# A change to a kernel

A Trainium2 kernel in raw Bass. Each change is traced through the code before it is run; then its result is given, and at the end why.

## The reference

~~~python
import numpy as np
import jax
import jax.numpy as jnp
def _softmax(x, axis=-1):
    return jax.nn.softmax(x, axis=axis)
def _gelu(x):
    return jax.nn.gelu(x, approximate=True)
def _silu(x):
    return jax.nn.silu(x)
def _sigmoid(x):
    return jax.nn.sigmoid(x)
def _layernorm(x, axis=-1, eps=1e-05):
    m = jnp.mean(x, axis=axis, keepdims=True)
    v = jnp.var(x, axis=axis, keepdims=True)
    return (x - m) / jnp.sqrt(v + eps)
def _scatter_add(tgt, idx, src, axis=0):
    return tgt.at[idx].add(src)
def _segment_sum(src, seg, n):
    return jax.ops.segment_sum(src, seg, n)
kernel_name = 'mk_gnn_resnorm_d2_gnn_r64_06a3cc'
def setup_inputs(seed: int=0):
    np.random.seed(seed)
    _w = jnp.asarray
    def _rec_inputs():
        import jax
        import jax.numpy as jnp
        _gk = jax.random.key(seed)
        x = -0.0008691 + 1 * jax.random.normal(jax.random.fold_in(_gk, 1), (100000, 128), jnp.float32)
        src = jax.random.randint(jax.random.fold_in(_gk, 2), (25000,), 0, 100000, jnp.int32)
        dst = jnp.minimum((100000 * jax.random.uniform(jax.random.fold_in(_gk, 3), (25000,)) ** 2.0).astype(jnp.int32), 99999)
        _o = jnp.argsort(dst, stable=True)
        src = src[_o]
        dst = dst[_o]
        return (x, src, dst)
    x, src, dst = _rec_inputs()
    def _L0_gnn_setup():
        import jax, jax.numpy as jnp
        import numpy as np
        N_ATOMS = 10000
        N_EDGES = 10000
        IN_F = 128
        OUT_F = 128
        key = jax.random.key(seed)
        k1, k2, k3, k4, k5, k6 = jax.random.split(key, 6)
        atom_features = jax.random.normal(k1, (N_ATOMS, IN_F), dtype=jnp.float32)
        edge_indices = jax.random.randint(k2, (2, N_EDGES), 0, N_ATOMS, dtype=jnp.int64)
        bm_lim = 1.0 / np.sqrt(IN_F * 2)
        bu_lim = 1.0 / np.sqrt(IN_F + OUT_F)
        W_msg = jax.random.uniform(k3, (IN_F * 2, OUT_F), jnp.float32, -bm_lim, bm_lim)
        b_msg = jax.random.uniform(k4, (OUT_F,), jnp.float32, -bm_lim, bm_lim)
        W_upd = jax.random.uniform(k5, (IN_F + OUT_F, OUT_F), jnp.float32, -bu_lim, bu_lim)
        b_upd = jax.random.uniform(k6, (OUT_F,), jnp.float32, -bu_lim, bu_lim)
        return {'atom_features': atom_features, 'edge_indices': edge_indices, 'W_msg': W_msg, 'b_msg': b_msg, 'W_upd': W_upd, 'b_upd': b_upd}
    _L0_gnn_all = _L0_gnn_setup()
    _L0_gnn_in = {k: v for k, v in _L0_gnn_all.items() if k in ('W_msg', 'b_msg', 'W_upd', 'b_upd')}
    del _L0_gnn_all
    def _L1_gnn_setup():
        import jax, jax.numpy as jnp
        import numpy as np
        N = 50000
        E = 25000
        IN = 128
        OUT = 128
        H = 4
        HD = OUT // H
        key = jax.random.key(seed)
        k1, k2, k3, k4, k5 = jax.random.split(key, 5)
        x = jax.random.normal(k1, (N, IN), dtype=jnp.float32)
        edge_index = jax.random.randint(k2, (2, E), 0, N, dtype=jnp.int64)
        W = jax.random.normal(k3, (OUT, IN), dtype=jnp.float32) * (1.0 / np.sqrt(IN))
        att_src = jax.random.normal(k4, (1, H, HD), dtype=jnp.float32) * 0.1
        att_dst = jax.random.normal(k5, (1, H, HD), dtype=jnp.float32) * 0.1
        return {'x': x, 'edge_index': edge_index, 'W': W, 'att_src': att_src, 'att_dst': att_dst}
    _L1_gnn_all = _L1_gnn_setup()
    _L1_gnn_in = {k: v for k, v in _L1_gnn_all.items() if k in ('W', 'att_src', 'att_dst')}
    del _L1_gnn_all
    return {'x': x, 'src': src, 'dst': dst, 'L0_gnn_W_msg': _L0_gnn_in['W_msg'], 'L0_gnn_b_msg': _L0_gnn_in['b_msg'], 'L0_gnn_W_upd': _L0_gnn_in['W_upd'], 'L0_gnn_b_upd': _L0_gnn_in['b_upd'], 'L1_gnn_W': _L1_gnn_in['W'], 'L1_gnn_att_src': _L1_gnn_in['att_src'], 'L1_gnn_att_dst': _L1_gnn_in['att_dst']}
def reference(x, src, dst, L0_gnn_W_msg, L0_gnn_b_msg, L0_gnn_W_upd, L0_gnn_b_upd, L1_gnn_W, L1_gnn_att_src, L1_gnn_att_dst):
    import jax
    import jax.numpy as jnp
    def _L0_gnn_ref(atom_features, edge_indices, W_msg, b_msg, W_upd, b_upd):
        import jax, jax.numpy as jnp
        import numpy as np
        N_ATOMS = 10000
        N_EDGES = 10000
        IN_F = 128
        OUT_F = 128
        src, dst = (edge_indices[0], edge_indices[1])
        edge_in = jnp.concatenate([atom_features[src], atom_features[dst]], axis=-1)
        messages = edge_in @ W_msg + b_msg
        agg = jax.ops.segment_sum(messages, dst, num_segments=atom_features.shape[0])
        upd_in = jnp.concatenate([atom_features, agg], axis=-1)
        return upd_in @ W_upd + b_upd
    def _L1_gnn_ref(x, edge_index, W, att_src, att_dst):
        import jax, jax.numpy as jnp
        import numpy as np
        N = 50000
        E = 25000
        IN = 128
        OUT = 128
        H = 4
        HD = OUT // H
        n = x.shape[0]
        loops = jnp.arange(n, dtype=edge_index.dtype)
        ei = jnp.concatenate([edge_index, jnp.stack([loops, loops])], axis=1)
        src, dst = (ei[0], ei[1])
        h = (x @ W.T).reshape(n, H, HD)
        a_src = jnp.sum(h * att_src, axis=-1)
        a_dst = jnp.sum(h * att_dst, axis=-1)
        alpha = a_src[src] + a_dst[dst]
        alpha = jax.nn.leaky_relu(alpha, negative_slope=0.2)
        m = jax.ops.segment_max(alpha, dst, num_segments=n)
        e = jnp.exp(alpha - m[dst])
        s = jax.ops.segment_sum(e, dst, num_segments=n)
        e = e / s[dst]
        msg = h[src] * (e[:, :, None] + 1.0)
        out = jax.ops.segment_sum(msg, dst, num_segments=n)
        return out.reshape(n, -1)
    edge_index = jnp.stack([src, dst])
    x = _layernorm(x + _L0_gnn_ref(x, edge_index, L0_gnn_W_msg, L0_gnn_b_msg, L0_gnn_W_upd, L0_gnn_b_upd), axis=-1)
    x = _layernorm(x + _L1_gnn_ref(x, edge_index, L1_gnn_W, L1_gnn_att_src, L1_gnn_att_dst), axis=-1)
    return x
_drawn_inputs = setup_inputs
def setup_inputs(seed=0):
    import zlib
    import numpy as np
    out = dict(_drawn_inputs(seed))
    spreads = {}
    factors = {'L0_gnn_b_msg': 8.0, 'L1_gnn_att_dst': 4.43}
    for name, (base, spread) in spreads.items():
        noise = np.random.default_rng([zlib.crc32(name.encode()), seed]).standard_normal(out[name].shape)
        drawn = base * np.exp(spread * noise) if base else spread * noise
        out[name] = jnp.asarray(drawn.astype(out[name].dtype))
    for name, factor in factors.items():
        out[name] = (out[name] * factor).astype(out[name].dtype)
    return out
~~~

## The kernel

This version passes the check below. Parts that the changes do not touch are left out, as marked.

~~~python
from contextlib import ExitStack
import numpy as np
import concourse.bass as bass
from concourse import mybir
F32, BF16, I32 = mybir.dt.float32, mybir.dt.bfloat16, mybir.dt.int32
ALU = mybir.AluOpType
ACT = mybir.ActivationFunctionType
AX = mybir.AxisListType
P = 128
EPS = 1e-5
ROOT_EPS = EPS ** 0.5
SLOPE = 0.2
# ... lines 13 to 21 left out
def build(nc, x, src, dst, w_msg, b_msg, w_upd, b_upd, w_att, att_src, att_dst, out, delta_table, src_rows, node_rows):
    N, D = x.shape
    E = src.shape[0]
    H, HD = att_src.shape[1], att_src.shape[2]
    T = -(-E // P)
    ST = 4
    NV = T // ST
# ... lines 29 to 31 left out
    SUMF = HD // 2
# ... lines 33 to 40 left out
    assert D == P and T == NV * ST and NV == LOOPS * BODY + 1 and N == FULL * GROUP + TAIL * J
    assert NG - C1 == 4 and T * P - E < T
    EDGES_LAST = E - (P - 1) * T
    HA = D + H
# ... lines 45 to 55 left out
    with ExitStack() as ctx:
        def sb(name, shape, dt=F32):
            return ctx.enter_context(nc.sbuf_tensor(name, shape, dt))
# ... lines 59 to 62 left out
        bank = ctx.enter_context(nc.psum_tensor("bank", [P, 8, 512], F32))
        rows = sb("rows", [P, T, D])
        src_i = sb("src_i", [P, T], I32)
        dst_i = sb("dst_i", [P, T], I32)
        dst_read = sb("dst_read", [P, T], I32)
        dst_write = sb("dst_write", [P, T], I32)
        next_first = sb("next_first", [P, 1], I32)
        same = sb("same", [P, T])
        is_last = sb("is_last", [P, T])
        not_last = sb("not_last", [P, T])
        in_first = sb("in_first", [P, T])
        in_tail = sb("in_tail", [P, T])
        deg = sb("deg", [P, T])
        ones_t = sb("ones_t", [P, T])
        ends = sb("ends", [P, 2])
        heads_all = sb("heads_all", [P, 8 * H, T])
        node_a = heads_all[:, 0:2 * H, :]
        edge_a, hA, hB, hC, hD, hE = [heads_all[:, k * H:(k + 1) * H, :] for k in range(2, 8)]
        carry4 = sb("carry4", [P, H])
        carry_row = sb("carry_row", [P, D])
        carry_deg = sb("carry_deg", [P, 1])
        carry_from = sb("carry_from", [P, P])
        back_from = sb("back_from", [P, P])
        ident = sb("ident", [P, P])
        ones_f = sb("ones_f", [P, P])
        ones_b = sb("ones_b", [P, P], BF16)
        w_yz = sb("w_yz", [P, 2 * D])
        w_m1 = sb("w_m1", [P, D])
# ... lines 91 to 97 stand in the diff
        q_z = sb("q_z", [P, 2, 2])
        root_z = sb("root_z", [P, 2, 2])
        s_z = sb("s_z", [P, 2, 2])
        eps_col = sb("eps_col", [P, 2])
        junk = sb("junk", [P, D])
        squares = sb("squares", [P, 2, 2, 2 * D], BF16)
        squares_e = sb("squares_e", [P, ST, D], BF16)
        ring = sb("ring", [P, 4, ST * D])
        e_t = sb("e_t", [P, 2, ST * D])
        delta = sb("delta", [P, 2, ST * D])
        y_src = delta
        y_e = sb("y_e", [P, 2, ST * D])
        ms_e = sb("ms_e", [P, ST])
        root_e = sb("root_e", [P, ST])
        r_e = sb("r_e", [P, ST])
        node = sb("node", [P, 2, ST * D])
        x1_t = sb("x1_t", [P, ST * D])
# ... lines 115 to 146 left out
        carry_made, carry_ready, carry_done = sem("carry_made"), sem("carry_ready"), sem("carry_done")
        dst_landed = sems("dst_landed", 4)
        sums_made, e1_made, et_ready, e2_made = sem("sums_made"), sem("e1_made"), sem("et_ready"), sem("e2_made")
# ... lines 150 to 158 left out
        own_weighted, weighted, summed = sem("own_weighted"), sem("weighted"), sem("summed")
        tail_made, tail_carry = sem("tail_made"), sem("tail_carry")
# ... lines 161 to 167 left out
        XT_BANK, YZ_BANK = 0, 2
        def atleast(eng, s, value):
            if not isinstance(value, int) or value > 0:
# ... lines 171 to 190 left out
        def is_end(v):
            return isinstance(v, int) and v == NV - 1
# ... lines 193 to 195 left out
        def parts_of(g):
            return TAIL if isinstance(g[0], int) and g[0] == NG - 1 else P
        def dense_order(gs):
            return [(g, None if isinstance(g[0], int) and g[0] == 0 else before(g)) for g in gs]
        def fills(v, i, s):
            return v // 2 + 1 if isinstance(v, int) else i * (BODY // 2) + s // 2 + 1
        def weight_features(eng, f):
            r = rows[:, :, f:f + SUMF]
            w = hE[:, f // HD, :].rearrange("p (t u) -> p t u", u=1).to_broadcast([P, T, SUMF])
# ... lines 205 to 208 left out
        def _(sp):
# ... lines 210 to 220 left out
            for a, b in ((0, 112), (112, P - 1)):
                sp.dma_start(src_i[a:b, :], src[a * T:b * T].rearrange("(p t) -> p t", t=T)).then_inc(src_loaded, 16)
                sp.dma_start(dst_i[a:b, :], dst[a * T:b * T].rearrange("(p t) -> p t", t=T)).then_inc(dst_loaded, 16)
            tail_edges = slice((P - 1) * T, E)
            sp.dma_start(src_i[P - 1:P, 0:EDGES_LAST], src[tail_edges].rearrange("(p t) -> p t", p=1)).then_inc(src_loaded, 16)
            sp.dma_start(dst_i[P - 1:P, 0:EDGES_LAST], dst[tail_edges].rearrange("(p t) -> p t", p=1)).then_inc(dst_loaded, 16)
            with nc.allow_non_contiguous_dma(reason="the first destination of each partition"):
                sp.dma_start(next_first[0:P - 1, :], dst[T:P * T - T + 1 + 0:T].rearrange("(p t) -> p t", t=1)
                             ).then_inc(dst_loaded, 16)
            def load_x(g):
                n, u, k = g
                if not isinstance(n, int) or n >= 4:
                    sp.wait_ge(xt_made, n - 3)
                if isinstance(n, int) and n == NG - 1:
                    sp.dma_start(x_in[0:TAIL, k, :], x_tail).then_inc(x_loaded[k], 16)
                elif isinstance(n, int):
# ... lines 237 to 240 left out
            def store_out(g):
                n, u, k = g
                sp.wait_ge(out_ready, 2 * n + 2)
                if isinstance(n, int) and n == NG - 1:
                    sp.dma_start(out_tail, out_st[0:TAIL, k, :]).then_inc(out_stored[k], 16)
                elif isinstance(n, int):
# ... lines 247 to 250 left out
            def ahead(g, by=3):
                n, u, k = g
                if isinstance(n, int) and n + by >= NG:
# ... lines 254 to 261 left out
            def step_a(v, i, s, gs, first):
# ... lines 263 to 265 left out
                if isinstance(v, int) and v < BODY:
                    zero_piece(Z0 - BODY + v)
                elif not isinstance(v, int) and s > 0:
# ... lines 269 to 280 left out
            def step_b(v, i, s, gs, first):
                dense(gs)
                if not first:
# ... lines 284 to 293 left out
            def step_c(v, i, s, gs, first):
# ... lines 295 to 312 left out
        def _(pool):
# ... lines 314 to 317 left out
            pool.memset(ones_b[:, :], 1.0)
# ... lines 319 to 325 left out
            pool.affine_select(out=head_mask, in_=head_mask, compare_op=ALU.is_ge, fill=0.0, base=0,
                               pattern=[[-HD, H]], channel_multiplier=1).then_inc(pool_const, 1)
            pool.wait_ge(pool_const, 6)
            pool.affine_select(out=head_mask, in_=head_mask, compare_op=ALU.is_ge, fill=0.0, base=HD - 1,
                               pattern=[[HD, H]], channel_multiplier=-1).then_inc(pool_const, 1)
# ... lines 331 to 336 left out
            def tile_of(buf, k, j):
                return buf[:, k, j * D:(j + 1) * D]
# ... lines 339 to 382 left out
            for f in range(SUMF, D, SUMF):
# ... lines 384 to 397 left out
        def _(pe):
# ... lines 399 to 408 left out
            pe.matmul(bank[:, 1, 2 * P:3 * P], ones_f[:, :], carry_from[:, :], start=True, stop=True)
# ... lines 410 to 418 left out
            def transpose_x(g):
# ... lines 420 to 423 left out
                for j in range(J):
                    mm = pe.transpose(bank[:, XT_BANK, j * P:j * P + parts], x_in[0:parts, k, j * D:(j + 1) * D],
                                      ident[0:parts, 0:parts])
                mm.then_inc(xt_made, 1)
            def make_yz(g):
                n, u, k = g
                parts = parts_of(g)
                pe.wait_ge(xt_ready, n + 1)
                for half in range(2):
                    atleast(pe, out_ready, 2 * n + half - 1)
                    b = YZ_BANK + half
                    pe.matmul(bank[0:parts, b, :], ones_b[:, 0:parts], bias_yz[:, :], start=True, stop=True)
                    for j in range(2):
                        r = (2 * half + j) * P
                        mm = pe.matmul(bank[0:parts, b, j * 256:j * 256 + 256], x_t[:, k % 2, r:r + parts], w_yz[:, :],
                                       start=False, stop=True, skip_group_check=True)
                    mm.then_inc(yz_made, 1)
            def transpose4(b, buf):
# ... lines 442 to 455 stand in the diff
                transpose4(1, ring[:, s % 4, :]).then_inc(a1_made, 1)
            def a2(v, s):
                pe.wait_ge(at_ready, v + 1)
# ... lines 459 to 469 stand in the diff
                    transpose_x(g)
                a2(v, s)
                if not is_end(v):
                    a1(v + 1, i, s + 1)
                for g, done in dense_order(gs):
                    if done is not None:
                        make_yz(done)
            a1(0, 0, 0)
            over_steps(pe, A0, A_PER, step_a)
            def e1(v, i, s):
                pe.wait_ge(dst_landed[s % 4], 16 * ST * (i + 1 if s < 4 else i + 2))
                if isinstance(v, int) and v == 0:
                    pe.wait_ge(at_ready, NV)
                atleast(pe, et_ready, v)
                transpose4(1, ring[:, s % 4, :]).then_inc(e1_made, 1)
# ... lines 485 to 493 stand in the diff
                transpose4(4, node[:, k, :]).then_inc(e3_made, 1)
# ... lines 495 to 500 stand in the diff
                mm.then_inc(e4_made, 1)
            def step_b(v, i, s, gs, first):
                order = dense_order(gs)
                for g, done in order[0:1]:
                    transpose_x(g)
                    make_yz(done)
                if not first:
                    e3(v - 1, (s + 1) % 2)
                e2(v, s)
                for g, done in order[1:]:
                    transpose_x(g)
                    make_yz(done)
                if not is_end(v):
# ... lines 514 to 525 stand in the diff
            def soft_matmul(count, lhsT, rhs, region):
                pe.wait_ge(soft_dve, count)
                pe.matmul(region, lhsT, rhs, start=True, stop=True).then_inc(soft_pe, 1)
            pe.wait_ge(a_kept, NV)
            soft_matmul(SOFT_BACK1, back_from[:, :], hA[:, :, 0], bank[:, 6, 0:H])
            def c3(v, k):
                pe.wait_ge(y2_made, v + 1)
                atleast(pe, yt_ready, v)
                transpose4(1, y_e[:, k, :]).then_inc(c3_made, 1)
            def c4(v, k):
                pe.wait_ge(yt_ready, v + 1)
                atleast(pe, h2_made, v - 1)
                if isinstance(v, int) and v == 0:
                    pe.wait_ge(soft_dve, SOFT_BACK1 + 1)
                for j in range(ST):
                    mm = pe.matmul(bank[:, 6 - 2 * k + j // 2, (j % 2) * HA:(j % 2 + 1) * HA], e_t[:, k, j * P:(j + 1) * P],
                                   w_ha[:, 0:HA], start=True, stop=True)
                mm.then_inc(c4_made, 1)
            def step_c(v, i, s, gs, first):
                order = dense_order(gs)
                for g, done in order[0:1]:
                    transpose_x(g)
                if not first:
                    c3(v - 1, (s + 1) % 2)
                for g, done in order[0:1]:
                    make_yz(done)
                for g, done in order[1:]:
                    transpose_x(g)
                    make_yz(done)
                if not first:
                    c4(v - 1, (s + 1) % 2)
            over_steps(pe, C0, C_PER, step_c)
            make_yz(LAST_GROUP)
            c3(NV - 1, (NV - 1) % 2)
            c4(NV - 1, (NV - 1) % 2)
            pe.wait_ge(h2_made, NV)
            soft_matmul(SOFT_MAX, ones_f[:, :], rest, bank[:, 1, :])
# ... lines 563 to 570 stand in the diff
                transpose4(s % 2, x_in[:, s % 4, :]).then_inc(d_t_made, 1)
            def d_h(v, s):
                pe.wait_ge(d_t_ready, v + 1)
                atleast(pe, parts_made, v - 1)
                for j in range(ST):
                    c = slice(j * P, (j + 1) * P)
                    mm = pe.matmul(bank[:, 2 + s % 2, c], e_t[:, s % 2, c], w_h[:, :], start=True, stop=True)
                mm.then_inc(d_h_made, 1)
            def total_x1(v, s):
                atleast(pe, fin_made, v - 3)
                pe.matmul(bank[:, 4 + s % 4, :], ident[:, :], x_in[:, s % 4, :], start=True, stop=False)
            def total_terms(v, s):
                pe.wait_ge(parts_made, v + 1)
                b = 4 + s % 4
                pe.matmul(bank[:, b, :], ident[:, :], self_term[:, s % 2, :], start=False, stop=False)
                pe.matmul(bank[:, b, :], ident[:, :], edge_term[:, s % 2, :], start=False, stop=True).then_inc(total_made, 1)
            def step_d(v, i, s, gs, first):
                if not is_end(v):
                    d_transpose(v + 1, i, s + 1)
                total_x1(v, s)
# ... lines 591 to 600 stand in the diff
            def mean_square(out1, in_, squares_to):
                return nc.scalar.activation(squares_to, in_, ACT.Square, scale=float(D) ** -0.5, accum_out=out1)
            def dense_stats(g):
                n, u, k = g
                parts = parts_of(g)
                for half in range(2):
                    act.wait_ge(yz_made, 2 * n + half + 1)
                    for j in range(2):
                        last = mean_square(q_z[0:parts, half, j:j + 1], bank[0:parts, YZ_BANK + half, j * 256:j * 256 + 256],
                                           squares[0:parts, half, j, :])
                    last.then_inc(stats_done, 1)
                    act.wait_ge(stats_done, 2 * n + half + 1)
                    atleast(act, s_made, 2 * n + half - 1)
                    nc.scalar.activation(root_z[0:parts, half, :], q_z[0:parts, half, :], ACT.Sqrt,
                                         bias=eps_col[0:parts, 1:2]).then_inc(root_done, 1)
            def keep_a1(v, k):
                act.wait_ge(a1_made, v + 1)
                atleast(act, a2_made, v - 1)
                nc.scalar.copy(e_t[:, k, :], bank[:, 1, :]).then_inc(at_ready, 1)
# ... lines 620 to 624 left out
            def step_a(v, i, s, gs, first):
# ... lines 626 to 633 left out
            def keep_e1(v, k):
                act.wait_ge(e1_made, v + 1)
                if isinstance(v, int) and v < 2:
                    act.wait_ge(a2_made, NV)
                atleast(act, e2_made, v - 1)
                nc.scalar.copy(e_t[:, k, :], bank[:, 1, :]).then_inc(et_ready, 1)
# ... lines 640 to 643 left out
            def edge_squares(v, k, made, used, done):
# ... lines 645 to 650 left out
                nc.scalar.activation(root_e[:, :], ms_e[:, :], ACT.Sqrt, bias=eps_col[:, 1:2]).then_inc(done, 1)
            def step_b(v, i, s, gs, first):
# ... lines 653 to 655 left out
                if not first:
# ... lines 657 to 665 left out
            def keep_c3(v, k):
                act.wait_ge(c3_made, v + 1)
                atleast(act, c4_made, v - 1)
                nc.scalar.copy(e_t[:, k, :], bank[:, 1, :]).then_inc(yt_ready, 1)
            def step_c(v, i, s, gs, first):
                order = dense_order(gs)
                if not first:
# ... lines 673 to 682 left out
            def d_keep_t(v, s):
                act.wait_ge(d_t_made, v + 1)
                atleast(act, d_h_made, v - 1)
                nc.scalar.copy(e_t[:, s % 2, :], bank[:, s % 2, :]).then_inc(d_t_ready, 1)
            def root(v, s):
                act.wait_ge(mv_made, v + 1)
                atleast(act, rstd_made, v - 1)
                nc.scalar.activation(root_o[:, s % 2, :], mv[:, s % 2, :, 1], ACT.Sqrt, bias=eps_col[:, 0:1]
                                     ).then_inc(root_o_done, 1)
            def finish(v, i, s):
                act.wait_ge(norm_ready, v + 1)
                atleast(act, out_scattered[s % 4], 16 * ST * i)
                for j in range(ST):
                    c = slice(j * D, (j + 1) * D)
                    last = nc.scalar.activation(out_st[:, s % 4, c], bank[:, 4 + s % 4, c], ACT.Identity,
                                                bias=shift[:, s % 2, j:j + 1], scale=rstd[:, s % 2, j:j + 1])
                last.then_inc(fin_made, 1)
# ... lines 700 to 709 stand in the diff
            finish(NV - 2, (NV - 2) // 4, NV - 2)
            root(NV - 1, NV - 1)
            finish(NV - 1, (NV - 1) // 4, NV - 1)
        @block.vector
        def _(dve):
            v_ = nc.vector
            chain = {"setup": 0, "masks": 0, "soft": 0}
            def mask_step(ins):
                chain["masks"] += 1
                ins.then_inc(masks_chain, 1)
                dve.wait_ge(masks_chain, chain["masks"])
            def centre(out_, in_, k):
                mask_step(v_.tensor_reduce(means[:, k:k + 1], in_, AX.X, ALU.add))
                mask_step(v_.tensor_scalar(means[:, k:k + 1], means[:, k:k + 1], 1.0 / D, None, ALU.mult))
                return v_.tensor_scalar(out_, in_, means[:, k:k + 1], None, ALU.subtract)
            def make_masks():
                dve.wait_ge(dst_loaded, 64)
# ... lines 727 to 729 left out
                v_.tensor_tensor(same[:, 1:T], dst_i[:, 1:T], dst_i[:, 0:T - 1], ALU.is_equal)
                v_.tensor_tensor(not_last[:, 0:T - 1], dst_i[:, 0:T - 1], dst_i[:, 1:T], ALU.is_equal)
                v_.tensor_tensor(not_last[:, T - 1:T], dst_i[:, T - 1:T], next_first[:, :], ALU.is_equal)
                v_.tensor_copy(ends[:, 0:1], dst_i[:, 0:1])
                v_.tensor_scalar(dst_read[:, :], dst_i[:, :], float(N - 1), None, ALU.min)
                mask_step(v_.tensor_copy(ends[:, 1:2], dst_i[:, T - 1:T]))
# ... lines 736 to 739 left out
                v_.tensor_scalar(carry_from[:, :], ident[:, :], ends[:, 0:1], None, ALU.mult)
                v_.tensor_scalar(back_from[:, :], ident[:, :], ends[:, 1:2], None, ALU.mult)
                v_.tensor_tensor_scan(deg[:, :], same[:, :], ones_t[:, :], 0.0, ALU.mult, ALU.add).then_inc(masks_made, 1)
                dve.wait_ge(masks_made, 1)
            def make_weights():
# ... lines 745 to 747 left out
                mask_step(v_.tensor_tensor(u_x, u_x, ident[:, :], ALU.add))
                mask_step(centre(w_cx, u_x, 0))
                mask_step(centre(u_a, u_a, 1))
                mask_step(centre(b_rows, b_rows, 2))
# ... lines 752 to 758 left out
                mask_step(v_.tensor_copy(w_h[:, :], bank[:, 0, 3 * P:4 * P]))
                mask_step(v_.scalar_tensor_tensor(w_zy, w_h[:, :], 2.0, ident[:, :], ALU.mult, ALU.add))
                centre(w_zy, w_zy, 3).then_inc(setup_dve, 1)
                dve.wait_ge(setup_dve, 2)
                v_.scalar_tensor_tensor(carry_from[:, :], bank[:, 1, 2 * P:3 * P], ends[:, 1:2], upper, ALU.is_equal, ALU.mult)
                mask_step(v_.tensor_scalar(means[:, 0:1], ends[:, 0:1], 1.0, None, ALU.mult))
                v_.tensor_scalar(tr[3], upper, -1.0, 1.0, ALU.mult, ALU.add)
                mask_step(v_.tensor_scalar(junk[:, :], ident[:, :], -1.0, None, ALU.mult))
                mask_step(v_.tensor_tensor(tr[3], tr[3], junk[:, :], ALU.add))
                v_.scalar_tensor_tensor(back_from[:, :], bank[:, 1, 3 * P:4 * P], ends[:, 0:1], tr[3], ALU.is_equal, ALU.mult
                                        ).then_inc(carry_ready, 1)
                dve.wait_ge(setup_pe, 4)
                v_.tensor_scalar(w_m1[:, :], bank[:, 2, 0:P], ROOT_EPS, None, ALU.mult)
                v_.tensor_scalar(w_yc[:, D:2 * D], bank[:, 2, P:2 * P], ROOT_EPS, None, ALU.mult)
                for w in (w_yz, w_yc):
                    v_.tensor_scalar(w[:, 0:D], w_cx, ROOT_EPS, None, ALU.mult)
                v_.tensor_copy(w_yz[:, D:2 * D], bank[:, 3, 0:P])
                v_.tensor_copy(w_a[:, :], bank[:, 3, 2 * P:2 * P + 2 * H])
                v_.tensor_scalar(part[:, 0:D], b_rows, ROOT_EPS, None, ALU.mult)
                v_.tensor_copy(part[:, D:2 * D], bank[:, 3, P:2 * P])
                mask_step(v_.tensor_scalar(part[:, 2 * D:3 * D], bank[:, 2, 2 * P:3 * P], ROOT_EPS, None, ALU.mult))
                mask_step(v_.tensor_copy(piece, bias_f))
                mask_step(v_.tensor_scalar(acc_b, piece, ident[:, 0:1], None, ALU.mult))
                mask_step(v_.tensor_tensor(bias_rest, bias_f, piece, ALU.subtract))
                mask_step(v_.tensor_copy(piece, bias_rest))
# ... lines 784 to 791 stand in the diff
                last.then_inc(weights_ready, 1)
            def keep_xt(g):
                n, u, k = g
                parts = parts_of(g)
                dve.wait_ge(xt_made, n + 1)
                atleast(dve, yz_made, 2 * n - 2)
                src4 = bank[:, XT_BANK, :].rearrange("p (j r) -> p j r", j=J)[:, :, 0:parts]
                dst4 = x_t[:, k % 2, :].rearrange("p (j r) -> p j r", j=J)[:, :, 0:parts]
                v_.tensor_copy(dst4, src4).then_inc(xt_ready, 1)
            def finish_dense(g):
                n, u, k = g
                parts = parts_of(g)
                atleast(dve, out_stored[k], 16 * u)
                for half in range(2):
                    m = 2 * n + half + 1
                    dve.wait_ge(root_done, m)
                    v_.reciprocal(s_z[0:parts, half, :], root_z[0:parts, half, :]).then_inc(s_made, 1)
                    dve.wait_ge(s_made, m)
                    z2 = bank[0:parts, YZ_BANK + half, :].rearrange("p (j c) -> p j c", j=2)[:, :, D:2 * D]
                    s2 = s_z[0:parts, half, :].rearrange("p (j u) -> p j u", u=1).to_broadcast([parts, 2, D])
                    o2 = out_st[0:parts, k, half * 2 * D:(half + 1) * 2 * D].rearrange("p (j d) -> p j d", j=2)
                    v_.tensor_tensor(o2, z2, s2, ALU.mult).then_inc(out_ready, 1)
            def scan_tile(v, s, j):
                t = v * ST + j
                got = bank[:, 5 + 2 * (s % 2), j * D:(j + 1) * D]
                if isinstance(t, int) and t == 0:
                    v_.tensor_copy(rows[:, 0, :], got).then_inc(scanned, 1)
                    return
                dve.wait_ge(scanned, t)
                v_.scalar_tensor_tensor(rows[:, bass.ds(t, 1), :].rearrange("p a d -> p (a d)"),
                                        rows[:, bass.ds(t - 1, 1), :].rearrange("p a d -> p (a d)"),
                                        same[:, bass.ds(t, 1)], got, ALU.mult, ALU.add).then_inc(scanned, 1)
            def step_a(v, i, s, gs, first):
                order = dense_order(gs)
                for g, done in order:
                    keep_xt(g)
                dve.wait_ge(a2_made, v + 1)
                for j in range(ST):
                    scan_tile(v, s, j)
                for g, done in order:
                    if done is not None:
                        finish_dense(done)
# ... lines 834 to 841 stand in the diff
            def col(buf, t):
                return buf[:, bass.ds(t, 1)]
            def row(t):
                return rows[:, bass.ds(t, 1), :].rearrange("p a d -> p (a d)")
            def make_sums(v, i, s):
                k = s % 2
                atleast(dve, delta_written[k], 16 * ST * (fills(v, i, s) - 1))
                for j in range(ST):
                    t = v * ST + j
                    last = v_.scalar_tensor_tensor(delta[:, k, j * D:(j + 1) * D], carry_row[:, :], col(in_first, t), row(t),
                                                   ALU.mult, ALU.add)
                last.then_inc(sums_made, 1)
            def make_delta(v, s):
                k = s % 2
                dve.wait_ge(sums_made, v + 1)
                dve.wait_ge(e2_made, v + 1)
                for j in range(ST):
                    c = slice(j * D, (j + 1) * D)
                    last = v_.scalar_tensor_tensor(delta[:, k, c], bank[:, 6 + j // 2, (j % 2) * 2 * D + D:(j % 2 + 1) * 2 * D],
                                                   col(deg, v * ST + j), delta[:, k, c], ALU.mult, ALU.add)
# ... lines 862 to 884 left out
            def stored_before(v, i, s):
                return v // 2 if isinstance(v, int) else i * (BODY // 2) + s // 2
            def step_b(v, i, s, gs, first):
                order = dense_order(gs)
                if not first:
# ... lines 890 to 899 left out
                if not first:
# ... lines 901 to 912 left out
            def heads(buf):
                return buf[:, :, :]
            def bc(mask):
                return mask[:, :].rearrange("p (u t) -> p u t", u=1).to_broadcast([P, H, T])
            def back_scan(buf, first_value):
                for h in range(H):
                    last = v_.tensor_tensor_scan(buf[:, h, ::-1], not_last[:, ::-1], buf[:, h, ::-1], 0.0, ALU.mult, ALU.add)
                return last
            def add_carry(buf, mask, op=ALU.add):
                for h in range(H):
                    last = v_.scalar_tensor_tensor(buf[:, h, :], mask[:, :], carry4[:, h:h + 1], buf[:, h, :], ALU.mult, op)
# ... lines 924 to 938 left out
            soft(v_.tensor_tensor(heads(hE), heads(hC), pen_last.rearrange("p (u t) -> p u t", u=1).to_broadcast([P, H, T]),
# ... lines 940 to 950 left out
            def keep_h2(v, k):
                dve.wait_ge(r2_made, v + 1)
                dve.wait_ge(c4_made, v + 1)
                for j in range(ST):
                    b, c0 = 6 - 2 * k + j // 2, (j % 2) * HA
                    v_.tensor_scalar(row(v * ST + j), bank[:, b, c0:c0 + D], r_e[:, j:j + 1], None, ALU.mult)
# ... lines 957 to 975 left out
            def step_c(v, i, s, gs, first):
                order = dense_order(gs)
                third = not isinstance(v, int) or v >= 2
# ... lines 979 to 982 left out
                if not first:
# ... lines 984 to 994 left out
                if not first:
# ... lines 996 to 1008 left out
            for h in range(H):
                last = v_.tensor_scalar(rest[:, h * P:(h + 1) * P], ident[:, :], hB[:, h, T - 1:T], None, ALU.mult)
# ... lines 1011 to 1059 left out
            for f in range(0, D, SUMF):
                if f > 0:
                    dve.wait_ge(weighted, f // SUMF)
                for d in range(f, f + SUMF):
                    last = v_.tensor_tensor_scan(rows[:, :, d], same[:, :], rows[:, :, d], 0.0, ALU.mult, ALU.add)
                last.then_inc(summed, 1)
            dve.wait_ge(tail_made, 1)
            v_.tensor_copy(carry_row[:, :], bank[:, 7, 0:D]).then_inc(tail_carry, 1)
            dve.wait_ge(tail_carry, 1)
            def edge_sum(v, s):
                k = s % 2
                atleast(dve, total_made, v - 1)
                for j in range(ST):
                    t = v * ST + j
                    v_.scalar_tensor_tensor(edge_term[:, k, j * D:(j + 1) * D], carry_row[:, :], col(in_first, t), row(t),
                                            ALU.mult, ALU.add)
            def self_part(v, s):
                k = s % 2
                dve.wait_ge(d_h_made, v + 1)
                hd = bank[:, 2 + k, :].rearrange("p (j h c) -> p j h c", h=H, c=HD)
                w = hC[:, :, bass.ds(v * ST, ST)].rearrange("p h (j u) -> p j h u", u=1).to_broadcast([P, ST, H, HD])
                v_.tensor_tensor(self_term[:, k, :].rearrange("p (j h c) -> p j h c", h=H, c=HD), hd, w, ALU.mult
                                 ).then_inc(parts_made, 1)
            def norms(v, s):
                k = s % 2
                dve.wait_ge(total_made, v + 1)
                atleast(dve, norm_ready, v - 1)
                for j in range(ST):
                    last = v_.bn_stats(bn6[:, k, j, :], bank[:, 4 + s % 4, j * D:(j + 1) * D])
                last.then_inc(stats_made, 1)
                dve.wait_ge(stats_made, v + 1)
                v_.tensor_tensor(mv[:, k, :, 0], bn6[:, k, :, 1], bn6[:, k, :, 4], ALU.add)
                v_.tensor_tensor(cv_sum[:, :], bn6[:, k, :, 2], bn6[:, k, :, 5], ALU.add)
                v_.tensor_tensor(m_diff[:, :], bn6[:, k, :, 1], bn6[:, k, :, 4], ALU.subtract).then_inc(diff_made, 1)
                dve.wait_ge(diff_made, v + 1)
                v_.scalar_tensor_tensor(m_sq[:, :], m_diff[:, :], 0.25, m_diff[:, :], ALU.mult, ALU.mult).then_inc(m_sq_made, 1)
                dve.wait_ge(m_sq_made, v + 1)
                v_.scalar_tensor_tensor(mv[:, k, :, 1], cv_sum[:, :], 1.0 / D, m_sq[:, :], ALU.mult, ALU.add
                                        ).then_inc(mv_made, 1)
            def scales(v, s):
                k = s % 2
                dve.wait_ge(root_o_done, v + 1)
                atleast(dve, fin_made, v - 1)
                v_.reciprocal(rstd[:, k, :], root_o[:, k, :]).then_inc(rstd_made, 1)
                dve.wait_ge(rstd_made, v + 1)
                v_.scalar_tensor_tensor(shift[:, k, :], mv[:, k, :, 0], -0.5, rstd[:, k, :], ALU.mult, ALU.mult
# ... lines 1106 to 1116 stand in the diff
            scales(NV - 1, NV - 1)
_INS = ["x", "src", "dst", "L0_gnn_W_msg", "L0_gnn_b_msg", "L0_gnn_W_upd", "L0_gnn_b_upd", "L1_gnn_W", "L1_gnn_att_src",
        "L1_gnn_att_dst"]
def kernel(**inputs):
    import concourse.bacc as bacc
    from concourse.bass_utils import run_bass_kernel_spmd
    nc = bacc.Bacc("TRN2", target_bir_lowering=False, num_devices=1)
    arrays, args = {}, []
    for name in _INS:
        a = np.ascontiguousarray(inputs[name])
        arrays[f"in_{name}"] = a
        args.append(nc.dram_tensor(f"in_{name}", a.shape, mybir.dt.from_np(a.dtype), kind="ExternalInput").ap())
    n, d = inputs["x"].shape
    tiles = -(-inputs["src"].shape[0] // P)
    out = nc.dram_tensor("out", (n, d), F32, kind="ExternalOutput").ap()
    delta_table = nc.dram_tensor("delta_table", (-(-n // P) * P, d), F32, kind="Internal").ap()
    src_rows = nc.dram_tensor("src_rows", (P, tiles * d), F32, kind="Internal").ap()
# ... lines 1134 to 1137 left out
~~~

## The check

Each version is built for the chip and then run in the instruction-level simulator with its race detector on. The run must end, and the outputs must be finite and agree with the reference within bounds. A version can fail by a data race, a semaphore race, a deadlock, NaN or inf, wrong values, a read of memory that it has not written, or a refusal by the build. The simulator fills memory that was never written with NaN and refuses most reads of bytes that still belong to an earlier tile.

## Change 1, to the kernel above

~~~diff
--- before.py
+++ after.py
@@ -91,7 +91,7 @@
         w_yc = sb("w_yc", [P, 2 * D])
         w_ha = sb("w_ha", [P, D + 2 * H])
         w_h, w_a = w_ha[:, 0:D], w_ha[:, D:D + 2 * H]
-        bias_yz, bias_ym, bias_yc = [sb(name, [P, 4 * D], BF16) for name in ("bias_yz", "bias_ym", "bias_yc")]
+        bias_yz, bias_y, bias_c = [sb(name, [P, 4 * D], BF16) for name in ("bias_yz", "bias_y", "bias_c")]
         x_in = sb("x_in", [P, 4, J * D])
         x_t = sb("x_t", [P, 2, J * D])
         out_st = sb("out_st", [P, 4, J * D])
@@ -442,14 +442,6 @@
                 for j in range(ST):
                     mm = pe.transpose(bank[:, b, j * P:(j + 1) * P], buf[:, j * D:(j + 1) * D], ident[:, :])
                 return mm
-            def product_pairs(b, buf, w, bias):
-                for half in range(2):
-                    pe.matmul(bank[:, b + half, :], ones_b[:, :], bias[:, :], start=True, stop=True)
-                    for j in range(2):
-                        r = (2 * half + j) * P
-                        mm = pe.matmul(bank[:, b + half, j * 2 * D:(j + 1) * 2 * D], buf[:, r:r + P], w[:, :],
-                                       start=False, stop=True, skip_group_check=True)
-                return mm
             def a1(v, i, s):
                 pe.wait_ge(src_landed[s % 4], 16 * ST * (i + 1 if s < 4 else i + 2))
                 atleast(pe, at_ready, v)
@@ -459,11 +451,13 @@
                 atleast(pe, ysrc_made, v - 1)
                 atleast(pe, scanned, v * ST - ST)
                 b = 4 + 2 * (s % 2)
-                pe.matmul(bank[:, b, :], ones_b[:, :], bias_ym[:, :], start=True, stop=True)
+                pe.matmul(bank[:, b, :], ones_b[:, :], bias_y[:, :], start=True, stop=True)
+                pe.matmul(bank[:, b + 1, :], ones_b[:, :], bias_c[:, :], start=True, stop=True)
                 for j in range(ST):
                     c = slice(j * P, (j + 1) * P)
                     pe.matmul(bank[:, b, c], e_t[:, s % 2, c], w_yz[:, 0:D], start=False, stop=True, skip_group_check=True)
-                    mm = pe.matmul(bank[:, b + 1, c], e_t[:, s % 2, c], w_m1[:, :], start=True, stop=True)
+                    mm = pe.matmul(bank[:, b + 1, c], e_t[:, s % 2, c], w_m1[:, :], start=False, stop=True,
+                                   skip_group_check=True)
                 mm.then_inc(a2_made, 1)
             def step_a(v, i, s, gs, first):
                 for g, done in dense_order(gs):
@@ -485,9 +479,15 @@
             def e2(v, s):
                 pe.wait_ge(et_ready, v + 1)
                 atleast(pe, y_made, v)
-                if isinstance(v, int) and v == 0:
-                    pe.wait_ge(carry_done, 1)
-                product_pairs(6, e_t[:, s % 2, :], w_yc, bias_yc).then_inc(e2_made, 1)
+                for half in range(2):
+                    for j in range(2):
+                        t = (2 * half + j) * P
+                        pe.matmul(bank[:, 6 + half, j * 2 * D:(j + 1) * 2 * D], e_t[:, s % 2, t:t + P], w_yc[:, :],
+                                  start=True, stop=True)
+                    mm = pe.matmul(bank[:, 6 + half, :].rearrange("p (j c) -> p j c", j=2)[:, :, 0:D], ones_b[:, :],
+                                   bias_y[:, 0:2 * D].rearrange("p (j c) -> p j c", j=2),
+                                   start=False, stop=True, skip_group_check=True)
+                mm.then_inc(e2_made, 1)
             def e3(v, k):
                 pe.wait_ge(x1_made, v + 1)
                 atleast(pe, x1t_ready, v)
@@ -495,6 +495,8 @@
             def e4(v):
                 pe.wait_ge(x1t_ready, v + 1)
                 atleast(pe, a_kept, v)
+                if isinstance(v, int) and v == 0:
+                    pe.wait_ge(carry_done, 1)
                 for j in range(ST):
                     mm = pe.matmul(bank[:, 5, 2 * H * j:2 * H * (j + 1)], x1_t[:, j * P:(j + 1) * P], w_a[:, :],
                                    start=True, stop=True)
@@ -514,12 +516,12 @@
                     e1(v + 1, i, s + 1)
                 if not first:
                     e4(v - 1)
+            e1(0, 0, 0)
             pe.wait_ge(scanned, T)
             pe.wait_ge(ysrc_made, NV)
             pe.wait_ge(carry_ready, 1)
-            pe.matmul(bank[:, 7, 0:D], carry_from[:, :], rows[:, T - 1, :], start=True, stop=True)
-            pe.matmul(bank[:, 7, D:D + 1], carry_from[:, :], deg[:, T - 1:T], start=True, stop=True).then_inc(carry_made, 1)
-            e1(0, 0, 0)
+            pe.matmul(bank[:, 5, 0:D], carry_from[:, :], rows[:, T - 1, :], start=True, stop=True)
+            pe.matmul(bank[:, 5, D:D + 1], carry_from[:, :], deg[:, T - 1:T], start=True, stop=True).then_inc(carry_made, 1)
             over_steps(pe, B0, B_PER, step_b)
             e3(NV - 1, (NV - 1) % 2)
             e4(NV - 1)
@@ -563,8 +565,10 @@
             soft_matmul(SOFT_BACK2, back_from[:, :], hA[:, :, 0], bank[:, 4, 0:H])
             soft_matmul(SOFT_SUM, carry_from[:, :], hA[:, :, T - 1], bank[:, 5, 0:H])
             soft_matmul(SOFT_BACK3, back_from[:, :], hA[:, :, 0], bank[:, 6, 0:H])
-            pe.wait_ge(summed, H * HD // SUMF)
-            pe.matmul(bank[:, 7, 0:D], carry_from[:, :], rows[:, T - 1, :], start=True, stop=True).then_inc(tail_made, 1)
+            def tail_sums():
+                pe.wait_ge(summed, H * HD // SUMF)
+                pe.matmul(bank[:, 7, 0:D], carry_from[:, :], rows[:, T - 1, :], start=True, stop=True).then_inc(tail_made, 1)
+                pe.wait_ge(tail_carry, 1)
             def d_transpose(v, i, s):
                 pe.wait_ge(node_loaded[s % 4], 16 * (i + 1 if s < 4 else i + 2))
                 atleast(pe, d_t_ready, v - 1)
@@ -591,10 +595,10 @@
                 if not is_end(v):
                     d_h(v + 1, s + 1)
                 total_terms(v, s)
-            pe.wait_ge(tail_carry, 1)
             pe.wait_ge(soft_dve, SOFT_W)
             d_transpose(0, 0, 0)
             d_h(0, 0)
+            tail_sums()
             over_steps(pe, A0, 0, step_d)
         @block.scalar
         def _(act):
@@ -700,10 +704,15 @@
             def step_d(v, i, s, gs, first):
                 if not is_end(v):
                     d_keep_t(v + 1, s + 1)
-                if not isinstance(v, int) or v >= 2:
+                if isinstance(v, int) and v < 3:
+                    if v > 0:
+                        finish(v - 1, 0, v - 1)
+                    if v < 2:
+                        root(v, v)
+                    return
+                if not isinstance(v, int) or v > 3:
                     finish(v - 2, i if s >= 2 else i - 1, s + 2)
-                if not first:
-                    root(v - 1, s + 1)
+                root(v - 1, s + 1)
             act.wait_ge(c4_made, NV)
             d_keep_t(0, 0)
             over_steps(act, A0, 0, step_d)
@@ -784,8 +793,8 @@
                 mask_step(v_.scalar_tensor_tensor(acc_b, piece, ident[:, 1:2], acc_b, ALU.mult, ALU.add))
                 mask_step(v_.tensor_tensor(bias_f, bias_rest, piece, ALU.subtract))
                 mask_step(v_.scalar_tensor_tensor(acc_b, bias_f, ident[:, 2:3], acc_b, ALU.mult, ALU.add))
-                for bias, k in ((bias_yz, 1), (bias_ym, 0), (bias_yc, 2)):
-                    for c, m in ((0, 0), (1, k)):
+                for bias, blocks in ((bias_yz, (0, 1)), (bias_y, (0, 0)), (bias_c, (2, 2))):
+                    for c, m in enumerate(blocks):
                         last = v_.tensor_copy(bias[:, :].rearrange("p (a c) -> p a c", a=2)[:, :, c * D:(c + 1) * D],
                                               acc_b[:, m * D:(m + 1) * D].rearrange("p (u d) -> p u d", u=1
                                                                                     ).to_broadcast([P, 2, D]))
@@ -834,8 +843,8 @@
             make_weights()
             over_steps(dve, A0, A_PER, step_a)
             dve.wait_ge(carry_made, 1)
-            v_.tensor_copy(carry_deg[:, :], bank[:, 7, D:D + 1])
-            mask_step(v_.tensor_copy(carry_row[:, :], bank[:, 7, 0:D]))
+            v_.tensor_copy(carry_deg[:, :], bank[:, 5, D:D + 1])
+            mask_step(v_.tensor_copy(carry_row[:, :], bank[:, 5, 0:D]))
             v_.scalar_tensor_tensor(deg[:, :], in_first[:, :], carry_deg[:, :], deg[:, :], ALU.mult, ALU.add
                                     ).then_inc(carry_done, 1)
             dve.wait_ge(carry_done, 1)
@@ -1106,11 +1115,17 @@
                                         ).then_inc(norm_ready, 1)
             def step_d(v, i, s, gs, first):
                 edge_sum(v, s)
-                if not isinstance(v, int) or v >= 2:
+                if isinstance(v, int) and v < 3:
+                    if v > 0:
+                        scales(v - 1, v - 1)
+                    self_part(v, s)
+                    if v < 2:
+                        norms(v, v)
+                    return
+                if not isinstance(v, int) or v > 3:
                     scales(v - 2, s + 2)
                 self_part(v, s)
-                if not first:
-                    norms(v - 1, s + 3)
+                norms(v - 1, s + 3)
             over_steps(dve, A0, 0, step_d)
             scales(NV - 2, NV - 2)
             norms(NV - 1, NV - 1)
~~~

### Trace

1. The hunks, in order.
 - Names: `bias_ym`, `bias_yc` become `bias_y`, `bias_c`, same shape and dtype.
 - PE: `product_pairs` goes.
 - `a2`: bank `b` takes `bias_y`; bank `b+1` gets a `bias_c` matmul first, and the `w_m1` matmuls become `start=False`.
 - `e2`: the `carry_done` wait goes; in banks 6 and 7, two products of 256 columns with `start=True`, then one strided bias matmul with `start=False`.
 - `e4`: gains the `carry_done` wait (bank 5).
 - Carry: `e1(0,0,0)` moves before the carry matmuls, which go from bank 7 to bank 5.
 - Tail: bank 7 matmul and `tail_carry` wait move after `d_h(0, 0)`.
 - ACT `step_d` and DVE `step_d`: a new order for v < 4.
 - DVE bias fill: block lists (0,1), (0,0), (2,2). DVE carry copies read bank 5.

2. Names and fill. `for c, m in enumerate(blocks)` writes columns `c*D:(c+1)*D` of both halves. `bias_y` holds block 0 four times and `bias_c` block 2 four times, each 4·128 = 512 columns. `last.then_inc(weights_ready, 1)` still follows the last copy, the second half of `bias_c`. No printed line still names `bias_ym` or `bias_yc` after the change.

3. `a2`, v=0: b=4. `bias_y` covers all of bank 4 and `bias_c` all of bank 5, each with `start=True`. The products at j=0..3 cover 128 columns each with `start=False`, so every column's bit is set and each product adds. At v=1 the banks are 6 and 7; at v=48 (s even) they are 4 and 5 again. Bank `b+1` is free because of `atleast(pe, scanned, v * ST - ST)`: at v=2 that is 4, so all of tile 0's scans are over. Closed.

4. Does moving the c bias keep the sum? `make_delta` computes `bank c part * deg + delta`, so formerly c entered deg times. Now `scan_tile` adds c once per edge and `carry_from` carries it with the rows, while `deg` carries its own count. The sums agree: `w_m1` and `part[:, 2 * D:3 * D]` both hold `ROOT_EPS`. Closed on algebra.

5. `e2`, v=0, half=0, bank 6. Trip j=0 writes columns 0..255 with `start=True`. Trip j=1 writes columns 256..511 with `start=True`, same 128 partitions. Then the bias matmul with `start=False` writes columns 0..127 and 256..383, from `bias_y[:, 0:2 * D]` seen as two blocks of 128. Operand shapes match: 256 output columns against 256 moving columns, and the output stays within one bank.

6. Which bits are set when the bias matmul runs? The Trainium skill's PSUM page states that a matmul with `first_mm` clears the written bits, not the data, over the whole 2 KiB bank on the quadrants it writes, and then sets them only on its own columns. After j=0: bits 0..255 set. After j=1: the whole bank's bits are cleared, then 256..511 set. So columns 0..127 are clear and 256..383 are set.

7. The bias matmul without `first_mm` adds where the bit is set and overwrites where it is clear. Columns 256..383 become y + bias, as intended. Columns 0..127 become the bias alone: the product `e_t · w_yc[:, 0:D]` of tile j=0 is lost. Bank 7 does the same for tile j=2. Could a program-order effect save it? PE matmuls complete in program order, per the same skill, so j=1 always lands before the bias. `skip_group_check=True` alters no data and only turns off a check by its name.

8. The c part, columns 128..255 and 384..511, is not touched by the bias matmul and keeps its product; `delta` is therefore right. The lost part is the y part, the x side of the node's residual in layer 0. Which lines take it into `y_e` is left out. Its role shows in `w_yc[:, 0:D] = w_cx * ROOT_EPS`, and `y_made` is what `e2` waits on before reuse. With two tiles of four in every one of the 49 steps holding only a row-constant bias for their y part, the destination features of those tiles, which feed the norm and the attention, lose the x term that the y part carries.

9. Carry in bank 5. Before it PE waits `scanned, T` and `ysrc_made, NV`, so the readers of banks 4..7 from phase A are done. The two matmuls use columns 0..127 and 128 with `start=True`; no accumulation follows, so clearing harms nothing. DVE reads after `carry_made`. `e4(0)` overwrites bank 5 only after `carry_done`, which DVE increments after both copies. Removing the wait from `e2` is covered, since banks 6 and 7 no longer hold the carry; `deg` is read later on DVE after its own `carry_done` wait.

10. `e4`'s new wait needs v=0 as an int at the call `e4(v - 1)` with v=1. `over_steps` is left out; `keep_e1` likewise tests `v < 2` on ints. Not settled further, and not needed.

11. `e1(0,0,0)` earlier: it writes bank 1 after `at_ready, NV`. Its `dst_landed[0]` wait depends on Pool lines left out; no printed line ties that gather to the carry.

12. Tail. `d_transpose(0)` uses bank 0 and `d_h(0)` bank 2, while the tail uses bank 7. `total_x1(3)`, the first to reuse bank 7, comes after `pe.wait_ge(tail_carry, 1)`. `d_keep_t(0)` needs only `c4_made` and `d_t_made`. No cycle in the printed lines.

13. `step_d`, ACT: v=0 root 0; v=1 finish 0, root 1; v=2 finish 1; v=3 root 2; v=4 finish 2, root 3. DVE: v=0 self 0, norms 0; v=1 scales 0, self 1, norms 1; v=2 scales 1, self 2; v=3 self 3, norms 2; v=4 scales 2, self 4, norms 3. Each index appears once. `root(0)` needs `norms(0)`, which needs `total_terms(0)`, behind `d_h(1)`, behind `d_keep_t(1)`, issued before `root(0)`. At v=2 `scales(1)` needs `root(1)`, issued at v=1. At v=48 DVE does `scales(46)`, `norms(47)`, then the tail calls finish 47 and 48. No cycle.

14. Ranking. The one certain fault is in `e2`: the second `start=True` clears the bits of the first block, so the bias replaces y in tiles j=0 and j=2 of every step. It is finite, raises no error and needs no particular schedule. No race or stall found in steps 9 to 13 comes ahead of it. The forecast is a run that ends with wrong values.

Verdict before the run: it gives wrong values (chance of passing: 5 in 100).

### Result

The version gave wrong values.

~~~text
output 0 (100000, 128): relative error 2.871e-01 (under 2e-2 is asked for); farthest at (61287, 87): 2.4233431816101074 for -2.17879319190979
~~~

## Trying a fix

Steps 5 to 7 found it. The relative error 2.871e-01 against 2e-2, farthest at (61287, 87), fits finite rows whose y product was replaced by the bias after trip j=1 cleared trip j=0's bits in banks 6 and 7 of `e2`.

~~~diff
--- before.py
+++ after.py
@@ -484,5 +484,5 @@
                         t = (2 * half + j) * P
                         pe.matmul(bank[:, 6 + half, j * 2 * D:(j + 1) * 2 * D], e_t[:, s % 2, t:t + P], w_yc[:, :],
-                                  start=True, stop=True)
+                                  start=(j == 0), stop=True, skip_group_check=(j > 0))
                     mm = pe.matmul(bank[:, 6 + half, :].rearrange("p (j c) -> p j c", j=2)[:, :, 0:D], ones_b[:, :],
                                    bias_y[:, 0:2 * D].rearrange("p (j c) -> p j c", j=2),
~~~

Trip j=0 clears the bank and sets bits 0..255. Trip j=1 finds 256..511 clear, so it overwrites there and sets them. The strided bias then adds on 0..127 and 256..383. Sizes, semaphores and order stay as they were, and the failing run named no race or stall. The flag on j=1 follows `a2` and `make_yz`. What remains is a smaller value error that the first one hid. Chance of passing: 94 in 100.

The patched version passed the check.

The run confirms that keeping the first product's written bits until the bias matmul is enough for the check; the patched version was not run on a chip. The patch cures the fault and adds no wait. It gives up no part of the change: the strided bias matmul, the carry in bank 5, the tail order and the new `step_d` bodies stay. Those hunks passed together, none tested alone. The printed lines show no other place to mend.

## Why change 1 failed

The rule that decides the case is on the Trainium skill's PSUM page: on trn2 `first_mm` clears the written bits, not the data, over the whole 2 KiB bank on the written quadrants. Before the change, `product_pairs` wrote the bias over the whole bank first and added both products with `start=False`. By the same page a chip would also give wrong numbers for the failing version, without an error; that was not run.

The trace in hindsight. The forecast before the first run was right, by the true cause: steps 5 to 7 decided it.

One detail is false. Step 2 calls the last copy "the second half of `bias_c`". With `a=2` and `c=1` it writes columns 128..255 and 384..511, the second block of both halves; the conclusion about `weights_ready` still holds.

Step 8's path from `y_e` onward, step 10's `over_steps` and step 11's Pool lines rested on left-out code. Step 9's claim that `ysrc_made` covers the readers of banks 4 and 6 also rests on left-out lines.

To carry over. When a bias matmul with `start=False` is moved after several products that share a PSUM bank, replay the written bits: on trn2 each later `start=True` clears the bits of the earlier blocks in that bank on the quadrants it writes. A later accumulate onto those blocks would then overwrite them. Two ways to avoid this are to issue the accumulate before that `start=True`, or to let only the first product in that bank and those quadrants carry `start=True`.
